# A change to a kernel

A Trainium2 kernel in raw Bass. Each change is traced through the code before it is run; then its result is given, and at the end why.

## The inputs

From the reference program:

~~~python
kernel_name = 'mk_gnn_preln_d2_gnn_r64_2fb2da'
~~~

The reference program's inputs, by name, type and shape:

~~~text
x: float32 [50000, 64]
src: int32 [25000]
dst: int32 [25000]
edge_attr_64: float32 [25000, 64]
L0_gnn_Ws: float32 [4, 64, 256]
L0_gnn_attn_l: float32 [4, 4, 64]
L0_gnn_attn_r: float32 [4, 4, 64]
L0_gnn_gat_bias: float32 [4, 256]
L0_gnn_h_bias: float32 [64]
L1_gnn_W_full: float32 [192, 128]
L1_gnn_b_full: float32 [128]
L1_gnn_bn1_g: float32 [128]
L1_gnn_bn1_b: float32 [128]
L1_gnn_bn2_g: float32 [64]
L1_gnn_bn2_b: float32 [64]
~~~

## The kernel

This version passes the check below. Parts that the changes do not touch are left out, as marked.

~~~python
from contextlib import ExitStack
import concourse.bass as bass
from concourse import mybir
ALU = mybir.AluOpType
ACT = mybir.ActivationFunctionType
F32 = mybir.dt.float32
I32 = mybir.dt.int32
U8 = mybir.dt.uint8
BF16 = mybir.dt.bfloat16
AX_X = mybir.AxisListType.X
P = 128
D = 64
H = 4
L = 4
ROW = D + H
EDGE_W = D + 2 * H
HALF = 98
TILES = 2 * HALF
TPG = 4
GE = TPG * P
G = TILES // TPG
EP = TILES * P
CT = 7
CH = TILES // CT
CE = CT * P
Q = CH * H
# ... lines 27 to 32 left out
BIG = 1e30
# ... lines 34 to 52 left out
def build(nc, x, src, dst, edge_attr, Ws, attn_l, attn_r, gat_bias, h_bias, W_full, b_full,
# ... lines 54 to 71 left out
    def mem(stack, name, shape, dt=F32):
        return stack.enter_context(nc.sbuf_tensor(name, shape, dt))
    signals = []
    def sem(stack, name):
        signals.append(nc.alloc_semaphore(name=name))
        return signals[-1]
# ... lines 78 to 89 left out
    with top:
        wide = mem(top, "wide", [P, EP + 1])
        edge = mem(top, "edge", [P, TILES, ROW])
        row_of_x1 = mem(top, "row_of_x1", [P, TILES], I32)
        scatter_row = mem(top, "scatter_row", [P, TILES], I32)
        ident = mem(top, "ident", [P, P])
        ones = mem(top, "ones", [P, P])
# ... lines 97 to 106 left out
        const_logit = mem(top, "const_logit", [P, L, H])
        w_conv = mem(top, "w_conv", [P, 2 * D])
        w_conv3 = mem(top, "w_conv3", [D, 2 * D])
        bn_cols = mem(top, "bn_cols", [P, 5])
# ... lines 111 to 124 stand in the diff
        X_SLOTS = 4
        got = mem(got_mem, "got", [P, X_SLOTS, TPG, D])
        gathered = [pool_dma_sem(f"gathered{s}") for s in range(X_SLOTS)]
        def gather_x(pool, k):
            for t in range(TPG):
                tile = TPG * k + t
                for rows, to in ((src_row, edge[:, tile, 0:D]), (dst_row, got[:, k % X_SLOTS, t])):
                    pool.indirect_dma_start(
                        out=to, out_offset=None, in_=x,
                        in_offset=bass.IndirectOffsetOnAxis(ap=rows[:, tile:tile + 1], axis=0),
                    ).then_inc(gathered[k % X_SLOTS], 16)
# ... lines 136 to 143 stand in the diff
            w_sum = mem(st, "w_sum", [P, L, D])
            a_sum = mem(st, "a_sum", [P, 2, L, H])
            b_all = mem(st, "b_all", [P, L])
            steps_f = mem(st, "steps_f", [HALF + 1, 2, P + 2])
            steps_i = mem(st, "steps_i", [HALF + 1, 2, P + 2], I32)
            steps_low = mem(st, "steps_low", [HALF + 1, 2, P + 2])
            chain_t = mem(st, "chain_t", [D, L + 1, D])
# ... lines 151 to 157 stand in the diff
            dst_f = mem(st, "dst_f", [P, TILES])
            last_f = mem(st, "last_f", [P, TILES])
            tmp_f = mem(st, "tmp_f", [P, TILES])
            consts_set = sem(st, "consts_set")
# ... lines 162 to 173 left out
            def _(pool):
# ... lines 175 to 180 left out
                pool.memset(rows_i[:], 0).then_inc(consts_set, 1)
                pool.memset(ahead_i[:], 0).then_inc(consts_set, 1)
                pool.memset(ones[:], 1.0).then_inc(consts_set, 1)
                pool.memset(eps[:], EPS).then_inc(consts_set, 1)
                pool.memset(ident[:], 0.0).then_inc(consts_set, 1)
# ... lines 186 to 192 left out
            def _(sp):
# ... lines 194 to 201 left out
                for n, a in enumerate((src_pad, dst_pad[1:1 + EP], dst_pad[0:EP], dst_pad[2:2 + EP])):
                    sp.dma_start(rows_i[0:HALF, n], half(a)).then_inc(rows_loaded, 16)
                sp.dma_start(ahead_i[0:HALF], half(dst_pad[1 + P:1 + P + EP])).then_inc(rows_loaded, 16)
                sp.dma_start(ahead_i[HALF:HALF + 1, 0], one_row(dst_pad[1:1 + P])).then_inc(rows_loaded, 16)
                sp.dma_start(rows_i[HALF:HALF + 1, 2, 0, 0:1], pad_i[0:1, 448:449]).then_inc(rows_loaded, 16)
                for r in (0, D):
                    for l in range(L):
                        sp.dma_start(w_raw[r:r + D, l].rearrange("p h o -> p (h o)"), Ws[l]).then_inc(weights_loaded, 16)
# ... lines 210 to 214 left out
                for n, a in enumerate((attn_l, attn_r)):
                    flat = a.rearrange("l h f -> (l h f)")
                    sp.dma_start(a_raw[:, n].rearrange("p l n -> p (l n)"), lanes(flat, P)).then_inc(weights_loaded, 16)
                sp.dma_start(w_conv[:], W_full[0:P]).then_inc(weights_loaded, 16)
                sp.dma_start(w_conv3[:], W_full[P:P + D]).then_inc(weights_loaded, 16)
                for n, a in enumerate((b_full, bn1_g, bn1_b)):
                    sp.dma_start(bn_cols[:, n:n + 1], one_col(a)).then_inc(weights_loaded, 16)
                for n, a in enumerate((bn2_g, bn2_b)):
                    sp.dma_start(bn_cols[0:D, 3 + n:4 + n], one_col(a)).then_inc(weights_loaded, 16)
                sp.wait_ge(dve_step, KEEP_READY)
                sp.dma_start(half(keep_row[0:EP]), keep_u[:]).then_inc(keep_stored, 16)
# ... lines 226 to 228 left out
            def _(v):
                count = [0]
                def link(ins):
                    count[0] += 1
# ... lines 233 to 239 stand in the diff
                link(v.tensor_copy(ahead_f[:], ahead_i[:]))
                link(v.memset(steps_f[:], 1.0))
                link(v.tensor_tensor(steps_f[:, :, 1:2], rows_f[:, 1, :, P - 1:P], rows_f[:, 2, :, 0:1], ALU.subtract))
                link(v.tensor_tensor(steps_f[:, :, 2:2 + P], ahead_f[:], rows_f[:, 1], ALU.subtract))
# ... lines 244 to 246 left out
                link(v.tensor_copy(steps[:, :, 1], steps_low[:]))
                link(v.tensor_tensor(steps[:, :, 0], steps_f[:], steps_low[:], ALU.subtract))
                link(v.tensor_copy(limit[:], rows_f[0:HALF, 1, :, P - 1]))
                v.wait_ge(pe_step, 1)
                link(v.tensor_copy(src_f[:], bank[0][:, 0:TILES]))
                link(v.tensor_copy(dst_f[:], bank[1][:, 0:TILES]))
                link(v.tensor_tensor(last_f[:], dst_f[:], bank[2][:, 0:TILES], ALU.not_equal))
                link(v.tensor_copy(src_row[:], src_f[:]))
                link(v.tensor_scalar(tmp_f[:], dst_f[:], float(N - 1), None, ALU.min))
                link(v.tensor_copy(dst_row[:], tmp_f[:]))
                assert count[0] == INDICES_READY
                link(v.tensor_scalar(tmp_f[:], dst_f[:], float(-FAR), None, ALU.add))
                link(v.tensor_tensor(tmp_f[:], tmp_f[:], last_f[:], ALU.mult))
# ... lines 260 to 268 stand in the diff
                for h in range(H):
                    r = (h % 2) * D
                    link(v.tensor_copy(w_heads[r:r + D, :, h // 2, :], w_raw[r:r + D, :, h, :]))
                v.wait_ge(ident_ready, 1)
                link(v.memset(w_row[:], 0.0))
                link(v.memset(w_edge0[:], 0.0))
                eye = ident[0:D, 0:D].unsqueeze(1).broadcast_to([D, L, D])
# ... lines 276 to 283 left out
                v.tensor_copy(chain_t[:, 0], ident[0:D, 0:D]).then_inc(dve_step, 1)
# ... lines 285 to 289 left out
                v.tensor_copy(w_row[D:P, :, 0:D], w_sum[D:P]).then_inc(dve_step, 1)
                count[0] += 1
                assert count[0] == WEIGHTS_SUMMED, count
                for l in range(L):
# ... lines 294 to 299 left out
                    v.tensor_scalar(c_rep[:], ones[0:D, :], const_h[:, l + 1:l + 2], None, ALU.mult).then_inc(dve_step, 1)
# ... lines 301 to 313 left out
            def _(t):
# ... lines 315 to 322 left out
                for l in range(L):
# ... lines 324 to 326 left out
                    t.matmul(bank[3][0:D, 2 * D:2 * D + 1], w_sum[0:D, l], const_h[:, l:l + 1], start=True, stop=True).then_inc(pe_step, 1)
# ... lines 328 to 334 left out
        with ExitStack() as st:
# ... lines 336 to 365 left out
            def _(pool):
                for k in range(X_SLOTS, G):
                    before = k - X_SLOTS
                    pool.wait_ge(centered, at(before))
                    pool.wait_ge(x_saved[k % SLOTS], 16 * (before // SLOTS + 1))
                    gather_x(pool, k)
            @block.sync
            def _(sp):
                def load(k, g, s, turn):
                    sp.wait_ge(reached_ready, at(k, back=1))
                    sp.sem_inc(sp_paced, 1)
                    sp.dma_start(sources[:], lanes(src_pad[bass.ds(k * GE, GE)], HALF)).then_inc(sources_in, 16)
# ... lines 378 to 393 left out
            def _(v):
# ... lines 395 to 398 left out
                def center(k, g, s, turn):
# ... lines 400 to 403 left out
                    v.tensor_reduce(stat[:, h, 0, :, 1], got[:, s], AX_X, ALU.add).then_inc(summed, 1)
# ... lines 405 to 411 left out
                def variance(k, g, s, turn):
                    v.wait_ge(squared, at(k))
                    v.tensor_reduce(stat[:, s % 2, 2].rearrange("p t e -> p (t e)"), square[:], AX_X, ALU.add).then_inc(summed2, 1)
                def normalize(k, g, s, turn):
# ... lines 416 to 418 left out
                    v.scalar_tensor_tensor(out=part, in0=part, scalar=0.0, in1=inner(stat[:, h, 3].rearrange("p t e -> p (t e)"), [P, 2 * TPG, D]),
                                           op0=ALU.max, op1=ALU.mult).then_inc(normed, 1)
                    v.wait_ge(normed, at(k))
                    v.tensor_tensor(edge[:, bass.ds(k * TPG, TPG), 0:D], norm[:, h, :, 0], norm[:, h, :, 1], ALU.subtract).then_inc(subtracted, 1)
                def reach(k, g, s, turn):
# ... lines 424 to 426 left out
                    v.tensor_scalar(reached[0:HALF, 1], sources[:], limit[:, 1:2], None, ALU.is_ge).then_inc(reached_ready, 1)
                def look_up(k, g, s, turn):
# ... lines 429 to 435 left out
                    for n, to in enumerate((not_above, equal_to)):
                        v.wait_ge(compared, k * COMPARES + (n + 1))
                        v.sem_inc(paced, 1)
                        v.tensor_reduce(to[:, tiles].rearrange("p (b t) -> p b t", b=2), matches[:, n], AX_X, ALU.add).then_inc(compared, 1)
# ... lines 440 to 443 left out
            def _(s_):
# ... lines 445 to 451 left out
                def scales(k, g, s, turn):
                    s_.wait_ge(summed2, at(k))
                    s_.activation(logs[:], stat[:, s % 2, 2].rearrange("p t e -> p (t e)"), ACT.Ln, bias=eps[:], scale=1.0 / D).then_inc(logged, 1)
                    s_.wait_ge(logged, at(k))
                    s_.activation(stat[:, s % 2, 3].rearrange("p t e -> p (t e)"), logs[:], ACT.Exp, scale=-0.5).then_inc(rstd, 1)
                def take(k, g, s, turn):
# ... lines 458 to 460 left out
                    s_.activation(wide[D:P, bass.ds(k * GE + 1, GE)], bank[0][D:P, :], ACT.Copy).then_inc(wide_ready, 1)
                def edge_out(k, g, s, turn):
# ... lines 463 to 469 left out
                    both = bank[5][:, 2 * (L - 1) * ROW:2 * (L - 1) * ROW + TPG * 2 * H].rearrange("p (t e) -> p t e", e=2 * H)
                    s_.activation(edge[:, tiles, D:ROW], both[:, :, 0:H], ACT.Copy)
                    s_.activation(self_logit[:, tiles], both[:, :, H:], ACT.Copy).then_inc(logits_ready, 1)
                pipelined(s_, ((2, scales), (3, take), (4, edge_out), (1, squares)), slots=SLOTS)
            @block.tensor
            def _(t_):
                for signal in (norm_in_psum, edges_in_psum, searched):
                    t_.sem_inc(signal, AHEAD)
                def transposes(k, g, s, turn):
                    t_.wait_ge(normed, at(k))
                    t_.wait_ge(wide_ready, at(k, back=1))
                    for t in range(TPG):
                        last = t_.transpose(bank[0][:, t * P:(t + 1) * P], norm[:, s % 2, t].rearrange("p e f -> p (e f)"), ident[:])
# ... lines 483 to 493 left out
                def search(k, g, s, turn):
                    t_.wait_ge(reached_ready, at(k))
                    t_.wait_ge(looked_up, at(k, back=1))
                    for t in range(TPG):
                        to = bank[6 + t // 2][:, (t % 2) * (P + 2):(t % 2 + 1) * (P + 2)]
                        for n in range(4):
                            half, part = n // 2, n % 2
                            up_to = (HALF + 1, HALF)[half]
                            last = t_.matmul(to, reached[0:up_to, half, t * P:(t + 1) * P], steps[0:up_to, half, part], start=n == 0, stop=n == 3)
# ... lines 503 to 516 stand in the diff
                leaky_ready = sem(st, f"leaky_ready_{l}")
                logit_t = sem(st, f"logit_t_{l}")
                logit_ready = sem(st, f"logit_ready_{l}")
                scanned = sem(st, f"scanned_{l}")
                ends_t = sem(st, f"ends_t_{l}")
                chained = sem(st, f"chained_{l}")
                carry_t = sem(st, f"carry_t_{l}")
                shifted = sem(st, f"shifted_{l}")
                exped = sem(st, f"exped_{l}")
                alpha_q = sem(st, f"alpha_q_{l}")
# ... lines 527 to 529 left out
                def _(v):
                    count = [0]
                    def link(ins):
                        count[0] += 1
                        ins.then_inc(own, 1)
                        v.wait_ge(own, count[0])
                    for n, e in enumerate((edge[:, :, D:ROW], self_logit[:])):
                        if l > 0:
                            link(v.tensor_tensor(e, e, const_logit[:, l].unsqueeze(1).broadcast_to([P, TILES, H]), ALU.add))
                        for b in range(CT):
# ... lines 540 to 581 stand in the diff
                        link(v.tensor_copy(to[:, :, b0:b1], bank[4 + n][:, 0:(b1 - b0) * Q].rearrange("p (b s h) -> p s b h", s=CH, h=H)))
                @block.scalar
                def _(s_):
                    for n in range(2):
                        for m in range(2):
                            cols = GE if m == 0 else CE - GE
                            s_.wait_ge(logit_t, 2 * n + m + 1)
                            s_.activation(logit[:, n, m * GE:m * GE + cols], bank[2 * n + m][0:Q, 0:cols], ACT.Copy).then_inc(logit_ready, 1)
                    for n in range(2):
                        s_.wait_ge(shifted, n + 1)
                        s_.activation(logit[:, n], logit[:, n], ACT.Exp).then_inc(exped, 1)
                @block.tensor
                def _(t):
                    for n in range(2):
                        t.wait_ge(leaky_ready, CT * (n + 1))
                        for b in range(CT):
                            last = t.transpose(bank[2 * n + b // 4][0:Q, (b % 4) * P:(b % 4 + 1) * P], leaky[:, n, b], ident[:])
                            if b == 3:
                                last.then_inc(logit_t, 1)
# ... lines 601 to 610 stand in the diff
                    for b in range(CT):
                        last = t.transpose(bank[4 + b // 4][:, (b % 4) * Q:(b % 4 + 1) * Q], logit[:, 0, b * P:(b + 1) * P], ident[0:Q, 0:Q])
                        if b == 3:
                            last.then_inc(alpha_t, 1)
                    last.then_inc(alpha_t, 1)
        def messages(l, alpha):
            width = ROW if l < L - 1 else D
            first_row = EP if l < L - 1 else N
            with ExitStack() as st:
# ... lines 620 to 662 left out
                def _(v):
                    for signal in (scaled_ready, summed, rows_ready, x_added):
                        v.sem_inc(signal, AHEAD)
                    def scale(k, g, s, turn):
                        tiles = bass.ds(g * TPG, TPG)
                        v.wait_ge(scaled_in_psum, at(k, back=2))
                        v.tensor_tensor(scaled[:, s], edge[:, tiles, 0:D].unsqueeze(2).broadcast_to([P, TPG, H, D]),
                                        inner(alpha[:, tiles], [P, TPG, H, D]), ALU.mult).then_inc(scaled_ready, 1)
                    def scan(k, g, s, turn):
# ... lines 672 to 674 left out
                        v.tensor_tensor_scan(out=wide[0:D, bass.ds(g * GE + 1, GE)], data0=keep[:, s], data1=bank[2 + s][0:D],
                                             initial=wide[0:D, bass.ds(g * GE, 1)], op0=ALU.mult, op1=ALU.add).then_inc(summed, 1)
# ... lines 677 to 687 left out
                    v.memset(wide[0:D, 0:1], 0.0).then_inc(sp_paced, 1)
                    pipelined(v, ((0, scale), (2, scan), (3, stage)))
                @block.scalar
                def _(s_):
# ... lines 692 to 699 left out
                    def to_ring(k, g, s, turn):
# ... lines 701 to 703 left out
                        s_.activation(ring[:, s], wide[:, bass.ds(g * GE + 1, GE)], ACT.Copy).then_inc(ring_ready, 1)
# ... lines 705 to 731 left out
        def spread(l):
            with ExitStack() as st:
# ... lines 734 to 806 left out
                def _(t_):
                    for signal in (through, dst_in_psum):
                        t_.sem_inc(signal, AHEAD)
                    def weights(k, g, s, turn):
                        t_.wait_ge(ended_ready, at(k, back=2))
                        t_.matmul(bank[s % 2][0:D], w_row[:, l, 0:D], wide[:, bass.ds(g * GE + 1, GE)], start=True, stop=True).then_inc(through, 1)
# ... lines 813 to 839 left out
                def _(v):
# ... lines 841 to 843 left out
                    def end(k, g, s, turn):
                        v.wait_ge(keep_in[s], turn * 16 + 16)
                        v.wait_ge(through, at(k))
                        v.scalar_tensor_tensor(out=ended[:, s % 2], in0=keep[:, s % 2], scalar=0.0, in1=bank[s % 2][0:D],
                                               op0=ALU.is_equal, op1=ALU.mult).then_inc(ended_ready, 1)
                    def back(k, g, s, turn):
# ... lines 850 to 852 left out
                        v.tensor_tensor_scan(out=h_new[:, s % 2, ::-1], data0=keep[:, s % 2, ::-1], data1=ended[:, s % 2, ::-1],
                                             initial=h_new[:, 1 - s % 2, 0:1], op0=ALU.mult, op1=ALU.add).then_inc(spread_out, 1)
# ... lines 855 to 862 left out
                    def n_sum(k, g, s, turn):
                        v.wait_ge(nodes_in[s], turn * 16 + 16)
                        v.tensor_reduce(n_stat[:, s, 0], nodes[:, s], AX_X, ALU.add).then_inc(n_summed, 1)
                    def n_center(k, g, s, turn):
                        v.wait_ge(n_summed, at(k))
                        v.wait_ge(n_in_psum, at(k, back=4))
                        v.scalar_tensor_tensor(out=n_norm[:, s, :, 0:D], in0=inner(n_stat[:, s, 0], [P, NODE_T2, D]), scalar=-1.0 / D,
                                               in1=nodes[:, s], op0=ALU.mult, op1=ALU.add).then_inc(n_centered, 1)
                    def n_variance(k, g, s, turn):
                        v.wait_ge(n_squared, at(k))
                        v.tensor_reduce(n_stat[:, s, 1], n_square[:], AX_X, ALU.add).then_inc(n_summed2, 1)
                    def n_normalize(k, g, s, turn):
                        part = n_norm[:, s, :, 0:D]
                        v.wait_ge(n_rstd, at(k))
                        v.scalar_tensor_tensor(out=part, in0=part, scalar=0.0, in1=inner(n_stat[:, s, 2], [P, NODE_T2, D]),
                                               op0=ALU.max, op1=ALU.mult).then_inc(n_normed, 1)
# ... lines 879 to 894 left out
                def _(s_):
                    s_.preload_act_table_set(ACT_TABLES)
                    s_.sem_inc(wide_ready, AHEAD)
                    def finish(k, g, s, turn):
                        s_.wait_ge(spread_out, at(k))
                        s_.sem_inc(act_paced, 1)
                        s_.activation(wide[D:P, bass.ds(g * GE + 1, GE)], h_new[:, s % 2], ACT.Copy).then_inc(wide_ready, 1)
# ... lines 902 to 905 left out
                    def n_scales(k, g, s, turn):
                        s_.wait_ge(n_summed2, at(k))
                        s_.activation(n_logs[:], n_stat[:, s, 1], ACT.Ln, bias=eps[:], scale=1.0 / D).then_inc(n_logged, 1)
                        s_.wait_ge(n_logged, at(k))
                        s_.activation(n_stat[:, s, 2], n_logs[:], ACT.Exp, scale=-0.5).then_inc(n_rstd, 1)
# ... lines 911 to 920 left out
        def attention_step(l):
            with ExitStack() as st:
                alpha = mem(st, f"alpha_{l}", [P, TILES, H])
                softmax_weights(l, alpha)
                messages(l, alpha)
# ... lines 926 to 938 stand in the diff
            block = st.enter_context(nc.Block())
            @block.gpsimd
            def _(pool):
                pool.iota(row_of_source[:], pattern=[[1, TILES]], base=0, channel_multiplier=TILES).then_inc(own_numbered, 1)
            @block.sync
            def _(sp):
                for s in range(CH):
                    sp.dma_start(keep_u[s * H:(s + 1) * H], lanes(keep_row[s * CE:(s + 1) * CE + 1], H)).then_inc(keep_in, 16)
            @block.vector
            def _(v):
                count = [0]
                def link(ins):
                    count[0] += 1
                    ins.then_inc(own, 1)
                    v.wait_ge(own, count[0])
                known, above, row, delta, own_row = tmp
                link(v.tensor_scalar(known[:], equal_to[:], 0.0, None, ALU.is_gt))
                link(v.tensor_scalar(above[:], not_above[:], 1.0, float(P * TILES - 1), ALU.is_equal, ALU.mult))
                link(v.tensor_scalar(row[:], not_above[:], -2.0, float(TILES), ALU.add, ALU.mult))
                link(v.tensor_tensor(row[:], row[:], tiles_before[:], ALU.add))
                link(v.tensor_tensor(row[:], row[:], above[:], ALU.add))
                v.wait_ge(own_numbered, 1)
                link(v.tensor_copy(own_row[:], row_of_source[:]))
                for first, other, to in ((EP, own_row, row_of_source), (N, src_f, row_of_x1)):
                    link(v.scalar_tensor_tensor(out=delta[:], in0=row[:], scalar=float(first), in1=other[:], op0=ALU.add, op1=ALU.subtract))
                    link(v.tensor_tensor(delta[:], delta[:], known[:], ALU.mult))
# ... lines 965 to 974 stand in the diff
                link(v.tensor_scalar(carry_in[:, 2:4], carry_in[:, 0:2], -1.0, BIG, ALU.add, ALU.mult))
                marks["keep_low"] = KEEP_LOW
            @block.tensor
# ... lines 978 to 985 stand in the diff
        bn_scale = mem(top, "bn_scale", [P, 2])
        with ExitStack() as st:
            l = L - 1
            keep = mem(st, "keep_last", [D, 2, GE], U8)
# ... lines 990 to 1058 left out
            def _(t_):
                for signal in (through, full_t, norm_in_psum, attr_in_psum, conv_ready):
                    t_.sem_inc(signal, AHEAD)
                def weights(k, g, s, turn):
                    t_.wait_ge(ended_ready, at(k, back=2))
                    t_.matmul(bank[s][0:D], w_row[:, l, 0:D], wide[:, bass.ds(g * GE + 1, GE)], start=True, stop=True).then_inc(through, 1)
# ... lines 1065 to 1092 left out
            def _(v):
# ... lines 1094 to 1098 left out
                def end(k, g, s, turn):
                    v.wait_ge(keep_in[s], turn * 16 + 16)
                    v.wait_ge(through, at(k))
                    v.scalar_tensor_tensor(out=ended[:, s], in0=keep[:, s], scalar=0.0, in1=bank[s][0:D],
                                           op0=ALU.is_equal, op1=ALU.mult).then_inc(ended_ready, 1)
                def back(k, g, s, turn):
# ... lines 1105 to 1107 left out
                    v.tensor_tensor_scan(out=h_new[:, s, ::-1], data0=keep[:, s, ::-1], data1=ended[:, s, ::-1],
                                         initial=h_new[:, 1 - s, 0:1], op0=ALU.mult, op1=ALU.add).then_inc(spread_out, 1)
                def center(k, g, s, turn):
                    count = [0]
                    def link(ins):
                        count[0] += 1
                        ins.then_inc(own, 1)
                        v.wait_ge(own, k * OWN + count[0])
# ... lines 1116 to 1131 left out
                    v.scalar_tensor_tensor(out=norm[:, s, :, 1], in0=inner(now[:, 0, :, 1], [P, TPG, D]), scalar=-1.0 / D,
                                           in1=here, op0=ALU.mult, op1=ALU.add).then_inc(centered, 1)
                def variance(k, g, s, turn):
                    v.wait_ge(squared, at(k))
                    v.tensor_reduce(stat[:, s, 2], square[:].rearrange("p (t f) -> p t f", f=D), AX_X, ALU.add).then_inc(summed2, 1)
                def normalize(k, g, s, turn):
                    v.wait_ge(rstd_ready, at(k))
                    part = norm[:, s].rearrange("p t e f -> p (t e) f")
                    v.scalar_tensor_tensor(out=part, in0=part, scalar=0.0, in1=inner(stat[:, s, 3], [P, 2 * TPG, D]),
                                           op0=ALU.max, op1=ALU.mult).then_inc(norm_ready, 1)
# ... lines 1142 to 1148 left out
                def link(ins):
                    count[0] += 1
                    ins.then_inc(own, 1)
                    v.wait_ge(own, count[0])
# ... lines 1153 to 1162 left out
            def _(s_):
# ... lines 1164 to 1174 left out
                def rstd(k, g, s, turn):
                    s_.wait_ge(summed2, at(k))
                    s_.activation(logs[:], stat[:, s, 2], ACT.Ln, bias=eps[:], scale=1.0 / D).then_inc(act_own, 1)
                    s_.wait_ge(act_own, k + 1)
                    s_.activation(stat[:, s, 3], logs[:], ACT.Exp, scale=-0.5).then_inc(rstd_ready, 1)
# ... lines 1180 to 1185 left out
                def keep_conv(k, g, s, turn):
                    s_.wait_ge(conv_ready, at(k))
                    s_.sem_inc(act_paced, 1)
                    s_.activation(wide[:, bass.ds(g * GE + 1, GE)], bank[5 + s][:], ACT.Identity, bias=bn_cols[:, 0:1]).then_inc(conv_kept, 1)
                pipelined(s_, ((1, finish), (4, rstd), (3, squares), (5, take), (6, keep_conv)), down=True, lead=LEAD)
                s_.wait_ge(summed2, at(G))
                s_.activation(moments[:, 2:3], moments[:, 1:2], ACT.Ln, bias=eps[:]).then_inc(act_own, 1)
                s_.wait_ge(act_own, G + 1)
                s_.activation(moments[:, 3:4], moments[:, 2:3], ACT.Exp, scale=-0.5).then_inc(rstd_ready, 1)
# ... lines 1195 to 1198 left out
        with ExitStack() as st:
# ... lines 1200 to 1204 left out
            gate = mem(st, "gate", [P, 2, GE])
# ... lines 1206 to 1215 left out
            arg_ready, ended, exped, logged, soft_ready, gate_ready, message_ready, summed, counted = [
                sem(st, f"{name}_conv") for name in ("arg_ready", "ended", "exped", "logged", "soft_ready", "gate_ready",
# ... lines 1218 to 1256 left out
            def _(s_):
# ... lines 1258 to 1266 left out
                def exponential(k, g, s, turn):
                    s_.wait_ge(arg_ready, at(k))
                    s_.activation(soft[:, s], soft[:, s], ACT.Exp, scale=-1.0).then_inc(exped, 1)
                def logarithm(k, g, s, turn):
                    s_.wait_ge(exped, at(k))
                    s_.activation(soft[:, s], soft[:, s], ACT.Ln, bias=1.0).then_inc(logged, 1)
                def sigmoid(k, g, s, turn):
                    s_.wait_ge(soft_ready, at(k))
                    s_.wait_ge(summed, at(k, back=2))
                    s_.activation(gate[D:P, s % 2], soft[0:D, s], ACT.Exp, scale=-1.0).then_inc(gate_ready, 1)
# ... lines 1277 to 1283 left out
                s_.activation(m2[:, 4:5], m2[:, 3:4], ACT.Ln, bias=eps[0:D]).then_inc(act_paced, 1)
                s_.wait_ge(act_paced, 2 * G + 1)
                s_.activation(m2[:, 5:6], m2[:, 4:5], ACT.Exp, scale=-0.5).then_inc(rstd_ready, 1)
            @block.vector
            def _(v):
# ... lines 1289 to 1293 left out
                def message(k, g, s, turn):
                    v.wait_ge(gate_ready, at(k))
                    v.tensor_tensor(gate[0:D, s % 2], gate[D:P, s % 2], soft[D:P, s], ALU.mult).then_inc(message_ready, 1)
                def scan(k, g, s, turn):
# ... lines 1298 to 1300 left out
                    v.tensor_tensor_scan(out=wide[0:D, bass.ds(g * GE + 1, GE)], data0=keep[:, s], data1=gate[0:D, s % 2],
                                         initial=wide[0:D, bass.ds(g * GE, 1)], op0=ALU.mult, op1=ALU.add).then_inc(summed, 1)
                def end(k, g, s, turn):
# ... lines 1304 to 1306 left out
                    v.scalar_tensor_tensor(out=last_sum[:, s % 2], in0=keep_next[:, s], scalar=0.0, in1=wide[0:D, bass.ds(g * GE + 1, GE)],
                                           op0=ALU.is_equal, op1=ALU.mult).then_inc(ended, 1)
# ... lines 1309 to 1315 left out
                def link(ins):
                    count[0] += 1
                    ins.then_inc(own, 1)
                    v.wait_ge(own, count[0])
# ... lines 1320 to 1325 left out
                v.tensor_tensor(m2[:, 3:4], m2[:, 1:2], m2[:, 2:3], ALU.subtract).then_inc(moments_ready, 1)
# ... lines 1327 to 1347 left out
        with ExitStack() as st:
# ... lines 1349 to 1411 left out
            def _(v):
# ... lines 1413 to 1416 left out
                def take2(k, g, s, turn):
                    v.wait_ge(n_in_psum, at(k))
                    v.wait_ge(n_out, at(k, back=2))
                    v.tensor_scalar(nodes_t[:, s % 2, 1], bank[1][:], affine[:, 0:1], affine[:, 1:2], ALU.mult, ALU.add).then_inc(n_taken2, 1)
                def variance(k, g, s, turn):
                    v.wait_ge(n_squared, at(k))
                    v.tensor_reduce(n_stat[:, s % OUT_SLOTS, 0], n_soft[:, s % OUT_SLOTS], AX_X, ALU.add).then_inc(n_summed2, 1)
                def normalize(k, g, s, turn):
                    v.wait_ge(n_rstd, at(k))
                    v.scalar_tensor_tensor(out=halves(n_norm[:, s % OUT_SLOTS]), in0=made(k)[:, :, :, 0:D], scalar=0.0,
                                           in1=inner(n_stat[:, s % OUT_SLOTS, 1].rearrange("p (b t) -> p b t", b=2), [P, 2, TPG, D]),
                                           op0=ALU.max, op1=ALU.mult).then_inc(n_normed, 1)
# ... lines 1429 to 1439 left out
            def _(s_):
# ... lines 1441 to 1451 left out
                def rstd(k, g, s, turn):
                    s_.wait_ge(n_summed2, at(k))
                    s_.activation(n_logs[:], n_stat[:, s % OUT_SLOTS, 0], ACT.Ln, bias=eps[:], scale=1.0 / D).then_inc(n_log, 1)
# ... lines 1455 to 1482 left out
~~~

## The check

Each version is built for the chip and then run in the instruction-level simulator with its race detector on. The run must end, and the outputs must be finite and agree with the reference within bounds. A version can fail by a data race, a semaphore race, a deadlock, NaN or inf, wrong values, a read of memory that it has not written, or a refusal by the build. The simulator fills memory that was never written with NaN and refuses most reads of bytes that still belong to an earlier tile.

## Change 1, to the kernel above

~~~diff
--- before.py
+++ after.py
@@ -111,14 +111,18 @@
         layer_mem = ExitStack()
         self_logit = mem(layer_mem, "self_logit", [P, TILES, H])
         row_of_source = mem(layer_mem, "row_of_source", [P, TILES], I32)
-        src_row = mem(layer_mem, "src_row", [P, TILES], I32)
-        dst_row = mem(layer_mem, "dst_row", [P, TILES], I32)
-        src_f = mem(layer_mem, "src_f", [P, TILES])
-        tiles_before = mem(layer_mem, "tiles_before", [P, TILES])
-        not_above = mem(layer_mem, "not_above", [P, TILES])
-        equal_to = mem(layer_mem, "equal_to", [P, TILES])
-        limit = mem(layer_mem, "limit", [HALF, 2])
-        steps = mem(layer_mem, "steps", [HALF + 1, 2, 2, P + 2], BF16)
+        gates = mem(layer_mem, "gates", [Q, 2, CE + 1], BF16)
+        reach = mem(layer_mem, "reach", [Q, 2, 2, CE], BF16)
+        carry_in = mem(layer_mem, "carry_in", [1, 4, Q])
+        first_mem = ExitStack()
+        src_row = mem(first_mem, "src_row", [P, TILES], I32)
+        dst_row = mem(first_mem, "dst_row", [P, TILES], I32)
+        src_f = mem(first_mem, "src_f", [P, TILES])
+        tiles_before = mem(first_mem, "tiles_before", [P, TILES])
+        not_above = mem(first_mem, "not_above", [P, TILES])
+        equal_to = mem(first_mem, "equal_to", [P, TILES])
+        limit = mem(first_mem, "limit", [HALF, 2])
+        steps = mem(first_mem, "steps", [HALF + 1, 2, 2, P + 2], BF16)
         banks = top.enter_context(nc.psum_tensor("banks", [P, 8, 512], F32))
         bank = [banks[:, n] for n in range(8)]
         got_mem = ExitStack()
@@ -136,8 +140,8 @@
         with ExitStack() as st:
             pad_i = mem(st, "pad_i", [1, 512], I32)
             last_keep = mem(st, "last_keep", [1, 4], U8)
-            w_raw = mem(st, "w_raw", [P, L, H, D])
-            a_raw = mem(st, "a_raw", [P, 2, L, H * D])
+            w_raw = wide[:, 1024:2048].rearrange("p (l h o) -> p l h o", l=L, h=H)
+            a_raw = wide[:, 2048:4096].rearrange("p (n l o) -> p n l o", n=2, l=L)
             prod = wide[:, 0:L * H * D].rearrange("p (l n) -> p l n", l=L)
             bias_raw = mem(st, "bias_raw", [P, L, H])
             hb = mem(st, "hb", [P, 1])
@@ -151,7 +155,7 @@
             wsum_t = mem(st, "wsum_t", [D, L, D])
             c_rep = mem(st, "c_rep", [D, P])
             rows_i = mem(st, "rows_i", [HALF + 1, 4, 2, P], I32)
-            rows_f = mem(st, "rows_f", [HALF + 1, 4, 2, P])
+            rows_f = wide[0:HALF + 1, 4096:5120].rearrange("p (n a q) -> p n a q", n=4, a=2)
             ahead_i = mem(st, "ahead_i", [HALF + 1, 2, P], I32)
             ahead_f = mem(st, "ahead_f", [HALF + 1, 2, P])
             keep_u = mem(st, "keep_u", [HALF, 2, P], U8)
@@ -233,7 +237,7 @@
                     ins.then_inc(dve_step, 1)
                     v.wait_ge(dve_step, count[0])
                 v.wait_ge(rows_loaded, 7 * 16)
-                link(v.tensor_copy(rows_f[:], rows_i[:]))
+                link(v.tensor_copy(rows_f, rows_i[:]))
                 assert count[0] == ROWS_CONVERTED
                 link(v.tensor_tensor(keep_u[:], rows_f[0:HALF, 1], rows_f[0:HALF, 2], ALU.is_equal))
                 assert count[0] == KEEP_READY
@@ -260,9 +264,9 @@
                 link(v.tensor_scalar(tmp_f[:], tmp_f[:], float(FAR), None, ALU.add))
                 link(v.tensor_copy(scatter_row[:], tmp_f[:]))
                 v.wait_ge(weights_loaded, WEIGHT_LOADS * 16)
-                link(v.tensor_reduce(w_sum[:], w_raw[:].rearrange("p l h o -> p l o h"), AX_X, ALU.add))
+                link(v.tensor_reduce(w_sum[:], w_raw.rearrange("p l h o -> p l o h"), AX_X, ALU.add))
                 for n in range(2):
-                    link(v.tensor_tensor(prod[:], w_raw[:].rearrange("p l h o -> p l (h o)"), a_raw[:, n], ALU.mult))
+                    link(v.tensor_tensor(prod[:], w_raw.rearrange("p l h o -> p l (h o)"), a_raw[:, n], ALU.mult))
                     link(v.tensor_reduce(a_sum[:, n], prod[:].rearrange("p l (h o) -> p l h o", h=H), AX_X, ALU.add))
                 link(v.tensor_reduce(b_all[:], bias_raw[:], AX_X, ALU.add))
                 link(v.tensor_tensor(b_all[:, L - 1:L], b_all[:, L - 1:L], hb[:], ALU.add))
@@ -503,14 +507,14 @@
                     last.then_inc(searched, 1)
                 pipelined(t_, ((3, transposes), (4, edges), (1, search)), slots=SLOTS)
         got_mem.close()
+        by_head = ident[0:Q, 0:Q].rearrange("p (s h) -> p h s", h=H)
         def softmax_weights(l, alpha):
             with ExitStack() as st:
                 leaky = mem(st, f"leaky_{l}", [P, 2, CT, Q])
                 logit = mem(st, f"logit_{l}", [Q, 2, CE])
                 fwd = mem(st, f"fwd_{l}", [Q, CE])
                 rev = mem(st, f"rev_{l}", [Q, CE])
-                stop_q = mem(st, f"stop_q_{l}", [Q, CE + 1])
-                ends = mem(st, f"ends_{l}", [1, 2, Q])
+                both = mem(st, f"both_{l}", [Q, CE])
                 chain = mem(st, f"chain_{l}", [1, 2, 2, Q + H])
                 carry = mem(st, f"carry_{l}", [Q, 2])
                 own = sem(st, f"own_{l}")
@@ -540,42 +544,47 @@
                             of = e[:, b:TILES:CT]
                             v.scalar_tensor_tensor(out=leaky[:, n, b].rearrange("p (s h) -> p s h", h=H), in0=of, scalar=SLOPE,
                                                    in1=of, op0=ALU.mult, op1=ALU.max).then_inc(leaky_ready, 1)
-                    link(v.tensor_scalar(stop_q[:], keep_q[:], -1.0, BIG, ALU.add, ALU.mult))
-                    link(v.memset(chain[:, 0], -BIG))
-                    link(v.memset(chain[:, 1], 0.0))
+                    keep_q, stop_q = gates[:, 0], gates[:, 1]
+                    for n, start in enumerate((-BIG, 0.0)):
+                        link(v.memset(chain[:, n], start))
                     v.wait_ge(logit_ready, 4)
-                    def both_ways(n, gate, op0, op1, start, values):
-                        before = dict(data0=gate[:, 0:CE], data1=values, op0=op0, op1=op1)
-                        behind = dict(data0=gate[:, 1:CE + 1][:, ::-1], data1=values[:, ::-1], op0=op0, op1=op1)
-                        link(v.tensor_tensor_scan(out=fwd[:], initial=start, **before))
-                        link(v.tensor_tensor_scan(out=rev[:, ::-1], initial=start, **behind))
-                        v.sem_inc(scanned, 1)
+                    def local(gate, op0, op1, start, values):
+                        v.tensor_tensor_scan(out=fwd[:], initial=start, data0=gate[:, 0:CE], data1=values, op0=op0, op1=op1).then_inc(scanned, 1)
+                        v.tensor_tensor_scan(out=rev[:, ::-1], initial=start, data0=gate[:, 1:CE + 1][:, ::-1], data1=values[:, ::-1],
+                                             op0=op0, op1=op1).then_inc(scanned, 1)
+                    def chain_ends(n, op0, op1, start):
                         v.wait_ge(ends_t, 2 * n + 2)
-                        for side in range(2):
-                            link(v.tensor_copy(ends[:, side], bank[side][0:1, 0:Q]))
-                        for h in range(H):
-                            way = lambda a, skip: a[:, skip + h:skip + Q:H]
-                            link(v.tensor_tensor_scan(out=way(chain[:, n, 0], H), data0=way(carry_in[:, 2 - 2 * n], 0),
-                                                      data1=way(ends[:, 0], 0), initial=start, op0=op0, op1=op1))
-                            link(v.tensor_tensor_scan(out=way(chain[:, n, 1], 0)[:, ::-1], data0=way(carry_in[:, 3 - 2 * n], 0)[:, ::-1],
-                                                      data1=way(ends[:, 1], 0)[:, ::-1], initial=start, op0=op0, op1=op1))
-                        v.sem_inc(chained, 1)
+                        by = lambda a: a.rearrange("a (h s) -> a h s", h=H)
+                        at_edges = lambda a: a.rearrange("a (s h) -> a h s", h=H)
+                        v.tensor_tensor_scan(out=at_edges(chain[:, n, 0, H:H + Q]), data0=by(carry_in[:, 2 - 2 * n]), data1=by(bank[0][0:1, 0:Q]),
+                                             initial=start, op0=op0, op1=op1).then_inc(chained, 1)
+                        v.tensor_tensor_scan(out=at_edges(chain[:, n, 1, 0:Q])[:, ::-1, ::-1], data0=by(carry_in[:, 3 - 2 * n])[:, ::-1, ::-1],
+                                             data1=by(bank[1][0:1, 0:Q])[:, ::-1, ::-1], initial=start, op0=op0, op1=op1).then_inc(chained, 1)
+                    def take_carry(n):
                         v.wait_ge(carry_t, 2 * n + 2)
                         link(v.tensor_copy(carry[:], bank[2][0:Q, 0:2]))
-                        link(v.tensor_tensor_scan(out=fwd[:], initial=carry[:, 0:1], **before))
-                        link(v.tensor_tensor_scan(out=rev[:, ::-1], initial=carry[:, 1:2], **behind))
-                    both_ways(0, stop_q, ALU.add, ALU.max, -BIG, logit[:, 0])
-                    link(v.tensor_tensor(fwd[:], fwd[:], rev[:], ALU.max))
-                    link(v.tensor_tensor(fwd[:], fwd[:], logit[:, 1], ALU.max))
+                    local(stop_q, ALU.add, ALU.max, -BIG, logit[:, 0])
+                    v.wait_ge(scanned, 2)
+                    link(v.tensor_tensor(both[:], fwd[:], rev[:], ALU.max))
+                    chain_ends(0, ALU.add, ALU.max, -BIG)
+                    link(v.tensor_tensor(both[:], both[:], logit[:, 1], ALU.max))
+                    take_carry(0)
+                    for side in range(2):
+                        link(v.scalar_tensor_tensor(out=both[:], in0=reach[:, 1, side], scalar=carry[:, side:side + 1], in1=both[:], op0=ALU.add, op1=ALU.max))
                     for n in range(2):
-                        v.tensor_tensor(logit[:, n], logit[:, n], fwd[:], ALU.subtract).then_inc(shifted, 1)
+                        v.tensor_tensor(logit[:, n], logit[:, n], both[:], ALU.subtract).then_inc(shifted, 1)
+                    v.wait_ge(exped, 1)
+                    local(keep_q, ALU.mult, ALU.add, 0.0, logit[:, 0])
                     v.wait_ge(exped, 2)
-                    both_ways(1, keep_q, ALU.mult, ALU.add, 0.0, logit[:, 0])
-                    link(v.tensor_tensor(rev[:], rev[:], logit[:, 0], ALU.subtract))
-                    link(v.tensor_tensor(fwd[:], fwd[:], rev[:], ALU.add))
-                    link(v.tensor_tensor(fwd[:], fwd[:], logit[:, 1], ALU.add))
-                    link(v.reciprocal(fwd[:], fwd[:]))
-                    v.tensor_tensor(logit[:, 0], logit[:, 0], fwd[:], ALU.mult).then_inc(alpha_q, 1)
+                    link(v.tensor_tensor(both[:], logit[:, 1], logit[:, 0], ALU.subtract))
+                    v.wait_ge(scanned, 4)
+                    chain_ends(1, ALU.mult, ALU.add, 0.0)
+                    link(v.tensor_tensor(both[:], both[:], fwd[:], ALU.add))
+                    link(v.tensor_tensor(both[:], both[:], rev[:], ALU.add))
+                    take_carry(1)
+                    for side in range(2):
+                        link(v.scalar_tensor_tensor(out=both[:], in0=reach[:, 0, side], scalar=carry[:, side:side + 1], in1=both[:], op0=ALU.mult, op1=ALU.add))
+                    v.tensor_tensor(logit[:, 0], logit[:, 0], both[:], ALU.divide).then_inc(alpha_q, 1)
                     to = alpha[:].rearrange("p (s b) h -> p s b h", b=CT)
                     for n, (b0, b1) in enumerate(((0, 4), (4, CT))):
                         v.wait_ge(alpha_t, n + 1)
@@ -601,10 +610,11 @@
                         last.then_inc(logit_t, 1)
                     t.wait_ge(logit_ready, 4)
                     for n in range(2):
-                        t.wait_ge(scanned, n + 1)
-                        t.matmul(bank[0][0:1, 0:Q], fwd[:, CE - 1:CE], ident[0:Q, 0:Q], start=True, stop=True).then_inc(ends_t, 1)
-                        t.matmul(bank[1][0:1, 0:Q], rev[:, 0:1], ident[0:Q, 0:Q], start=True, stop=True).then_inc(ends_t, 1)
-                        t.wait_ge(chained, n + 1)
+                        t.wait_ge(scanned, 2 * n + 1)
+                        t.matmul(bank[0][0:1, 0:Q], fwd[:, CE - 1:CE], by_head, start=True, stop=True).then_inc(ends_t, 1)
+                        t.wait_ge(scanned, 2 * n + 2)
+                        t.matmul(bank[1][0:1, 0:Q], rev[:, 0:1], by_head, start=True, stop=True).then_inc(ends_t, 1)
+                        t.wait_ge(chained, 2 * n + 2)
                         t.matmul(bank[2][0:Q, 0:1], chain[:, n, 0, 0:Q], ones[0:1, 0:1], start=True, stop=True).then_inc(carry_t, 1)
                         t.matmul(bank[2][0:Q, 1:2], chain[:, n, 1, H:H + Q], ones[0:1, 0:1], start=True, stop=True).then_inc(carry_t, 1)
                     t.wait_ge(alpha_q, 1)
@@ -926,13 +936,11 @@
             if l < L - 1:
                 spread(l)
             clear_signals()
-        keep_q = mem(layer_mem, "keep_q", [Q, CE + 1])
-        carry_in = mem(layer_mem, "carry_in", [1, 4, Q])
         with ExitStack() as st:
             keep_u = mem(st, "keep_u8", [Q, CE + 1], U8)
+            open_f = mem(st, "open_f", [Q, 2, CE])
             tmp = [mem(st, f"tmp{n}", [P, TILES]) for n in range(5)]
             own_numbered = sem(st, "own_numbered")
-            low = mem(st, "low", [Q, 2])
             keep_in = sem(st, "keep_in")
             own = sem(st, "own")
             low_t = sem(st, "low_t")
@@ -965,10 +973,15 @@
                     link(v.tensor_tensor(delta[:], delta[:], other[:], ALU.add))
                     link(v.tensor_copy(to[:], delta[:]))
                 v.wait_ge(keep_in, 16 * CH)
-                link(v.tensor_copy(keep_q[:], keep_u[:]))
-                link(v.tensor_reduce(low[:, 0:1], keep_q[:, 0:CE], AX_X, ALU.min))
-                link(v.tensor_reduce(low[:, 1:2], keep_q[:, 1:CE + 1], AX_X, ALU.min))
+                keep_q, stop_q = gates[:, 0], gates[:, 1]
+                link(v.tensor_copy(keep_q, keep_u[:]))
+                link(v.tensor_scalar(stop_q, keep_q, -1.0, BIG, ALU.add, ALU.mult))
+                link(v.tensor_tensor_scan(out=open_f[:, 0], data0=keep_u[:, 0:CE], data1=keep_u[:, 0:CE], initial=1.0, op0=ALU.mult, op1=ALU.min))
+                link(v.tensor_tensor_scan(out=open_f[:, 1, ::-1], data0=keep_u[:, 1:CE + 1][:, ::-1], data1=keep_u[:, 1:CE + 1][:, ::-1],
+                                          initial=1.0, op0=ALU.mult, op1=ALU.min))
                 KEEP_LOW = count[0]
+                link(v.tensor_copy(reach[:, 0], open_f[:]))
+                link(v.tensor_scalar(reach[:, 1], open_f[:], -1.0, BIG, ALU.add, ALU.mult))
                 v.wait_ge(low_t, 2)
                 for n in range(2):
                     link(v.tensor_copy(carry_in[:, n], bank[n][0:1, 0:Q]))
@@ -978,8 +991,9 @@
             def _(t):
                 t.wait_ge(own, marks["keep_low"])
                 for n in range(2):
-                    t.matmul(bank[n][0:1, 0:Q], low[:, n:n + 1], ident[0:Q, 0:Q], start=True, stop=True).then_inc(low_t, 1)
+                    t.matmul(bank[n][0:1, 0:Q], open_f[:, n, (CE - 1, 0)[n]:(CE, 1)[n]], by_head, start=True, stop=True).then_inc(low_t, 1)
         clear_signals()
+        first_mem.close()
         for l in range(L):
             attention_step(l)
         layer_mem.close()
~~~

### Trace

1. The diff, in order.
- Setup: `gates`, `reach` and `carry_in` join `layer_mem`; eight index and search tensors move to a new `first_mem`.
- `w_raw`, `a_raw` and `rows_f` become views of `wide`; three operands change form.
- `by_head` is a view of `ident`; `both` replaces `stop_q` and `ends`.
- Softmax vector: single local scans, head-major chain scans and carries applied through `reach`. Semaphores include `scanned`, `chained`, `ends_t`, `carry_t` and `exped`; banks in the changed lines are 0, 1 and 2.
- Softmax PE: waits of 2n+1 and 2n+2.
- Keep block: `low` becomes `open_f`; `gates` and `reach` are filled; then `first_mem.close()`.

2. Do the views in `wide` overlap? `prod` takes columns 0..1023. `w_raw` takes 1024..2047 (4·4·64 = 1024), `a_raw` 2048..4095 (2·4·256 = 2048), and `rows_f` 4096..5119 (4·2·128 = 1024). `wide` has 25089 columns. The ranges are disjoint. The vector engine reads the weights after `weights_loaded, WEIGHT_LOADS * 16`, and `rows_f` is written by a linked copy before use. Later writes such as `wide[D:P, bass.ds(k * GE + 1, GE)]` come in the next section. Setup lines left out might touch `wide`; no printed line does.

3. Is the stack order sound? `layer_mem` opens first, `first_mem` above it, `got_mem` above that. `got_mem` closes first, `first_mem` after the keep block, `layer_mem` after the layer loop. `src_f`, `tiles_before`, `not_above` and `equal_to` have their last printed reads in the keep block. `row_of_source` and `row_of_x1` stay alive. Bodies of `messages` and `spread` are partly left out; no printed line there reads a `first_mem` tensor.

4. Does space hold? Softmax before: `layer_mem` 3136+784+5752+3588+1792 = 15052 bytes, plus `stop_q` 3588 and `ends` 896. Now `layer_mem` is 3136+784+3588+7168+1792 = 16468 plus `both` 3584, a net growth of 516. The edge section grows by 3588+7168+1792 = 12548, while setup loses 16384 from the three buffers and so shrinks by 3836. The edge section's full sum cannot be formed, since its allocations are left out. The keep block holds 22220 + 897 + 7168 + 3920, about 34 KB above `top`, below the softmax's 45.7 KB.

5. Keep block. `keep_q` is written as bf16 0/1 from u8, linked. `stop_q` is (keep−1)·1e30, so 0 or a rounded −1e30, which is harmless as a barrier. The stop row starts at byte 1794, a multiple of 2, so legal for bf16. The scan gives state = min(keep·state, keep), a running product: forward over 0..895, backward over 896..1. Its ends are columns 895 and 0, which the matmul takes by `(CE - 1, 0)[n]:(CE, 1)[n]`. `KEEP_LOW` is taken after both linked scans, so PE reads finished data. `reach[:, 0]` and `reach[:, 1]` cover both sides before the block ends.

6. Does `by_head` reorder correctly? Moving column (h, s) is identity column 4s+h, so output 28h+s holds chunk s, head h. `carry_in` is made the same way, and `by` splits it as (h s). The chain output uses `"a (s h) -> a h s"` on `chain[:, n, 0, H:H + Q]`, cells 4..115 of 116. For h=0, s=0 that is cell 4; for h=3, s=27 it is cell 115. The stationary slices 0:112 and 4:116 then give each chunk its predecessor's or successor's state. The moving operand is fp32 in SBUF with 112 elements for a 112-column output; the 3-D view against a 2-D output has the same element count.

7. Does one scan over four heads leak state between heads? Forward, h=0, s=27 is followed by h=1, s=0. A leak needs chunk 0 to be fully open. Its 896 sorted edges would have to share one destination; any zero in the keep makes the product 0 and the barrier −1e30. The same holds backward from chunk 27, whose final keep comes from `keep_row[25088]`. That boundary byte is set in lines left out, but any destination change inside the chunk also closes it. Message ends elsewhere use keep equal to 0 as the segment end, consistent with that. No leak follows from printed lines.

8. The max pass. Old: a full scan with initial carry. New: local scan, then max(both, barrier + carry). With prefix product 1 the barrier is 0 and the carry arrives; with 0 it is about −1e30. `reach[:, 1, side]` and `carry[:, side:side + 1]` agree in side. The result is equal to the old one.

9. The sum pass: self − own + fwd + rev + reach·carry on both sides. That is the old expression, since own is counted in both local scans. The shifted maximum gives a term of 1, so the divisor is about 1 or more. `divide` on VectorE with two SBUF operands replaces reciprocal and multiply; the skill page on VectorE describes a hardware divide among its ALU operations.

10. Semaphores. `scanned` gets 1, 2 in pass 0 and 3, 4 in pass 1, all from the vector queue, which the Trainium skill on TensorE calls strict FIFO. PE waits 1, 2, then 3, 4. `ends_t` reaches 2 and 4, `chained` 2 and 4, `carry_t` 2 and 4; every wait matches. PE's pass 1 starts only after `chained` 2, so bank 0 and bank 1 reads by the pass 0 scans have finished. Bank 2 is rewritten after `chained` 4, past the linked copy of `take_carry(0)`. No cycle appears: PE needs scans, vector needs ends, PE needs chains, vector needs carries.

11. Does pass 1 overwrite `fwd` or `rev` while someone reads? PE's reads end by `ends_t` 2, waited in `chain_ends(0)`; the vector's own read into `both` is linked. `local` of pass 1 reads `logit[:, 0]` after `exped` 1, so its Exp is complete. `logit[:, 1]` waits for `exped` 2. `both` is rewritten after `exped` 2, which follows `shifted` 2, so both subtractions have read it. The two unlinked local scans write different tensors, and `scanned` 4 is waited before either is consumed. The final divide overwrites `logit[:, 0]` after those scans finished.

12. First write before first read: chain cells 0:4 and 112:116 come from the two linked memsets with starts −1e30 and 0. The name `reach` is also a nested function in the edge section, but local to that callback, so no clash reaches softmax. `keep_q` is rebound locally in both places that use it.

13. Forecast: the riskiest new access is the PE read of `fwd` and `rev` with pass 1 rewriting them; `v.wait_ge(ends_t, 2 * n + 2)` closes it. Residual risk sits in the 3-D operands of matmul and scan, the edge section's space, and users of `first_mem` tensors in unseen lines. The version is expected to pass.

Verdict before the run: it passes the check (chance of passing: 80 in 100).

### Result

The version was refused by the build.

~~~text
AssertionError: tensor_tensor_scan requires [partition, free] operands; got out=(1, 4, 28), data0=(1, 4, 28), data1=(1, 4, 28)
  line 934, in attention_step: softmax_weights(l, alpha)
  line 533, in softmax_weights: @block.vector
  line 569, in _: chain_ends(0, ALU.add, ALU.max, -BIG)
  line 559, in chain_ends: v.tensor_tensor_scan(out=at_edges(chain[:, n, 0, H:H + Q]), data0=by(carry_in[:, 2 - 2 * n]), data1=by(bank[0][0:1, 0:Q]),
~~~

## Trying a fix

The build says that `tensor_tensor_scan` takes `[partition, free]` operands and got (1, 4, 28) for `out`, `data0` and `data1`. The call is `chain_ends(0, ...)`. There `by` splits the 112 cells of `carry_in` and `bank[0]` into 4 heads of 28 chunks, and `at_edges` views the chain cells the same way. Step 13 left 3-D scan operands as a risk. The backward scan on `bank[1]` has the same slip; the other printed scans have one free dimension.

The inputs are contiguous in head-major order already, so only the chunk-major output needs the split. A repair can scan flat rows and reorder afterwards. Four scans per side would also do, but would undo the merging of heads. `leaky` is dead after `logit_ready` 4 and can hold the rows.

~~~diff
--- before.py
+++ after.py
@@ -557,8 +557,10 @@
                         by = lambda a: a.rearrange("a (h s) -> a h s", h=H)
                         at_edges = lambda a: a.rearrange("a (s h) -> a h s", h=H)
-                        v.tensor_tensor_scan(out=at_edges(chain[:, n, 0, H:H + Q]), data0=by(carry_in[:, 2 - 2 * n]), data1=by(bank[0][0:1, 0:Q]),
-                                             initial=start, op0=op0, op1=op1).then_inc(chained, 1)
-                        v.tensor_tensor_scan(out=at_edges(chain[:, n, 1, 0:Q])[:, ::-1, ::-1], data0=by(carry_in[:, 3 - 2 * n])[:, ::-1, ::-1],
-                                             data1=by(bank[1][0:1, 0:Q])[:, ::-1, ::-1], initial=start, op0=op0, op1=op1).then_inc(chained, 1)
+                        link(v.tensor_tensor_scan(out=leaky[0:1, 0, 0], data0=carry_in[:, 2 - 2 * n], data1=bank[0][0:1, 0:Q],
+                                                  initial=start, op0=op0, op1=op1))
+                        v.tensor_copy(at_edges(chain[:, n, 0, H:H + Q]), by(leaky[0:1, 0, 0])).then_inc(chained, 1)
+                        link(v.tensor_tensor_scan(out=leaky[0:1, 1, 0][:, ::-1], data0=carry_in[:, 3 - 2 * n][:, ::-1],
+                                                  data1=bank[1][0:1, 0:Q][:, ::-1], initial=start, op0=op0, op1=op1))
+                        v.tensor_copy(at_edges(chain[:, n, 1, 0:Q]), by(leaky[0:1, 1, 0])).then_inc(chained, 1)
                     def take_carry(n):
                         v.wait_ge(carry_t, 2 * n + 2)
~~~

Both scans now take (1, 112) operands, and each copy reads its row after a linked scan. `chained` still gains 2 per pass, and no memory is added. The PE transposes that read `leaky` end before `logit_ready` 4, so the reuse is ordered. Remaining risks are a closed chunk at each head boundary, `ALU.divide`, and space in later sections. The keep block already built a matmul with `by_head`, which lowers that risk. Chance of passing: 77 in 100.

The patched version was refused by the build.

~~~text
DOES NOT COMPILE: (TensorTensor: I-6416)Source Kernel "kernel:"File "kernel.py",line 589 [INTERNAL_ERROR] [NCC_IXCG966] Instruction engine check failed (DVE)
 6# 0x000056157733C59B in bin/walrus_driver
[cut]
~~~

### A second try, on top of the first

The first fault is gone: the scans are now accepted, and the back end reports another fault that it hid. It names a `TensorTensor` at line 589 and says `Instruction engine check failed (DVE)`; the trace is cut after that. The scan refused before stood on line 559. Counting on from it, the change's `v.tensor_tensor(logit[:, 0], logit[:, 0], both[:], ALU.divide)` stood on line 587, and the first patch added two lines above it, so it is line 589.

Its operands resemble those of the subtractions into `logit`, so the operation `ALU.divide` is the likely refusal. Step 9 inferred support for it from the divide among VectorE's ALU operations. The repair restores the linked `reciprocal` and `ALU.mult` of the passing kernel, and no other printed line divides.

~~~diff
--- before.py
+++ after.py
@@ -587,5 +587,6 @@
                     for side in range(2):
                         link(v.scalar_tensor_tensor(out=both[:], in0=reach[:, 0, side], scalar=carry[:, side:side + 1], in1=both[:], op0=ALU.mult, op1=ALU.add))
-                    v.tensor_tensor(logit[:, 0], logit[:, 0], both[:], ALU.divide).then_inc(alpha_q, 1)
+                    link(v.reciprocal(both[:], both[:]))
+                    v.tensor_tensor(logit[:, 0], logit[:, 0], both[:], ALU.mult).then_inc(alpha_q, 1)
                     to = alpha[:].rearrange("p (s b) h -> p s b h", b=CT)
                     for n, (b0, b1) in enumerate(((0, 4), (4, CT))):
~~~

Both instructions stood in the kernel that passed, with `fwd` where `both` is now, so the engine check should accept them. The reciprocal is linked, so the product reads a finished `both`, and `alpha_q` still gains 1. No space is added. What remains is the first real run of the rest: the `reach` passes, the flat scans with closed head boundaries, and the race checks on `fwd`, `rev` and `leaky`. Chance of passing: 80 in 100.

The patched version passed the check.

The run confirms both repairs for the check: flat scans with a later copy into chunk-major order, and `reciprocal` with `ALU.mult` in place of the divide. The patched version, which was not run on a chip, cures both refusals. It gives up the single divide and adds two copies per pass; the scan over all four heads and the carries through `reach` stay. The order it adds serves the reads of the `leaky` rows and, through the linked `reciprocal`, the product's read of `both`.

## Why change 1 failed

Two rules of the build decide this case. A scan takes one free dimension, which its own assertion states. The back end refuses a VectorE tensor-tensor divide, which the second refusal and the pass after that one line was replaced bear out.

Before the change, `way` took strided slices of 28 cells for one head at a time, and a linked `reciprocal` came before the product.

On a chip. The build refuses this version, so no program exists and nothing reaches a chip.

The trace in hindsight. Step 6 checked that the chain cells run from 4 to 115, and counted elements for the matmul operand only. That a scan accepts two free dimensions was assumed. Step 13 then named the 3-D operands as residual risk and still forecast a pass.

The printed code gave a hint: every scan whose operands are printed in full before the change has one free dimension, and the removed code ran eight strided scans per pass. That is a warning; the rule itself stands only in the message.

Step 9 was wrong to accept `divide`. An ALU operation that the engine uses inside its reciprocal does not show that a tensor-tensor instruction may take it. The removed lines, with `v.reciprocal` and then `ALU.mult`, were the proven form.

The reasoning of step 7 agrees with the run: the patched version also scans across all four heads in one row. The three-dimensional moving operand `by_head` of step 6 builds and passes. The space sums of step 4 recount correctly. One clause of step 11 holds for the vector engine only: its own reads come after `scanned` 4, while PE reads `fwd` after `scanned` 3, as the waits in step 10 say. That order is sound too.

To carry over. When a change gives a `tensor_tensor_scan` new operands, as when it merges several calls into one through `rearrange`, write out the shapes of the output, `data0` and `data1`: each must be [partition, free], whatever the element counts say. When it also swaps an operation, look for that operation in the same kind of instruction on the same engine; one refusal can hide the next.
